# A change to a kernel

A Trainium2 kernel in Tile for eight cores. Each change is traced through the code before it is run; then its result is given, and at the end why.

## The inputs

From the reference program:

~~~python
kernel_name = 'mk_seq_preln_d2_jaxref_r8_9f8cfd'
~~~

The reference program's inputs, by name, type and shape, before any split over the cores:

~~~text
L0_attn_x: bfloat16 [4, 512, 256]
L0_attn_q_kernel: bfloat16 [16, 256, 128]
L0_attn_kv_kernel: bfloat16 [2, 8, 256, 128]
L0_attn_out_kernel: bfloat16 [16, 128, 256]
L0_attn_q_norm_scale: bfloat16 [128]
L0_attn_k_norm_scale: bfloat16 [128]
L0_ffn_gate_w: bfloat16 [16, 256]
L0_ffn_w1: bfloat16 [16, 352, 256]
L0_ffn_w2: bfloat16 [16, 256, 176]
L0_ffn_shared_w1: bfloat16 [704, 256]
L0_ffn_shared_w2: bfloat16 [256, 352]
L1_attn_Wq: bfloat16 [256, 256]
L1_attn_Wk: bfloat16 [256, 256]
L1_attn_Wv: bfloat16 [256, 256]
L1_attn_Wo: bfloat16 [256, 256]
L1_attn_bo: bfloat16 [256]
L1_ffn_w1: bfloat16 [1024, 256]
L1_ffn_b1: bfloat16 [1024]
L1_ffn_w2: bfloat16 [256, 1024]
L1_ffn_b2: bfloat16 [256]
~~~

## The kernel

This version passes the check below. Parts that the changes do not touch are left out, as marked.

~~~python
import math
import ml_dtypes
import numpy as np
from concourse import bass, mybir
from concourse.libnrt import get_dma_mask_from_physical, logical_to_physical_core_id
BF, F16, F32, I32 = mybir.dt.bfloat16, mybir.dt.float16, mybir.dt.float32, mybir.dt.int32
ACT = mybir.ActivationFunctionType
ALU = mybir.AluOpType
AX = mybir.AxisListType
POOL = mybir.EngineType.Pool
ALL = [list(range(8))]
CORES = ("core_a", "core_b", "hbm")
ATTN_SCALE = 0.08838834764831845
SET_EXP, SET_LN_EXP, SET_GELU, SET_SILU = 0, 6, 10, 18
SUM_LO, SUM_HI = 1e-30, 1e30
# ... lines 16 to 57 left out
def kernel(tc, ins, outs):
    nc = tc.nc
    ins = {k: v[:] for k, v in ins.items()}
    V, S, G, P, SY = nc.vector, nc.scalar, nc.gpsimd, nc.tensor, nc.sync
# ... lines 62 to 68 left out
    with contextlib.ExitStack() as st:
# ... lines 70 to 72 left out
        sp = st.enter_context(tc.sbuf_pool(name="small", bufs=4))
# ... lines 74 to 89 left out
        ident16, cosT, sinT = big16[:, 0:128], big16[:, 128:640], big16[:, 640:1152]
# ... lines 91 to 93 left out
        S.dma_start(out=big16[:, 0:128], in_=big16_d[:, 0:128])
# ... lines 95 to 97 left out
        SY.dma_start(out=xin[:, 0:2], in_=xdt[:, 0:2])
        SY.dma_start(out=xin[:, 2:4], in_=xdt[:, 2:4])
        SY.dma_start(out=wk[:], in_=kvd[0].rearrange("n (p k) h -> p n k h", k=2))
        SY.dma_start(out=wq[:], in_=ins["L0_attn_q_kernel"].rearrange("n (p k) h -> p n k h", k=2))
        SY.dma_start(out=big16[:, 128:1152], in_=big16_d[:, 128:1152])
        SY.dma_start(out=wv[:], in_=kvd[1].rearrange("n (p k) h -> p n k h", k=2))
        SY.dma_start(out=big[:, 0:512], in_=big_d[:, 0:512])
# ... lines 105 to 111 left out
        SY.dma_start(out=nat1[96:128, :, 2, :], in_=sw1[bass.ds(pid * 32, 32)])
# ... lines 113 to 119 left out
        SY.dma_start(out=nat2[:, :, 352:384], in_=sw2[:, :, bass.ds(pid * 32, 32)])
        f1n = T0([128, 256], BF, "f1n")
        SY.dma_start(out=f1n[:], in_=ins["L1_ffn_w1"])
        f2n = T0([128, 2, 128], BF, "f2n")
        SY.dma_start(out=f2n[:], in_=ins["L1_ffn_w2"].rearrange("(k p) f -> p k f", p=128))
        natc = T0([128, 2, 256], BF, "natc")
        SY.dma_start(out=natc[0:96], in_=sw1[256:352])
        natc2 = T0([128, 2, 96], BF, "natc2")
        SY.dma_start(out=natc2[:], in_=sw2[:, :, 256:352])
        gwn = T0([16, 256], BF, "gwn")
        SY.dma_start(out=gwn[:], in_=ins["L0_ffn_gate_w"])
        wo = T0([128, 8, 256], BF, "wo")
        SY.dma_start(out=wo[:], in_=ins["L0_attn_out_kernel"].rearrange("n h d -> h n d"))
        xown = T([128, 2, 256], BF, "xown")
        SY.dma_start(out=xown[:], in_=xd[bass.ds(half * 256, 256)].rearrange("(t p) d -> p t d", p=128))
        l1w = T([128, 4, 2, 256], BF, "l1w")
        for i, nm in enumerate(("L1_attn_Wq", "L1_attn_Wk", "L1_attn_Wv")):
            SY.dma_start(out=l1w[:, i], in_=ins[nm].rearrange("(p k) c -> p k c", k=2))
        SY.dma_start(out=l1w[:, 3], in_=ins["L1_attn_Wo"].rearrange("(k p) c -> p k c", p=128))
        SY.dma_start(out=big[:, 512:1024], in_=big_d[:, 512:1024])
        sel = T([128, 25 * 128], BF, "sel")
        brow = T([128, 1024], BF, "brow")
        ones1 = T([128, 256], BF, "ones1")
        G.memset(ones1[:], 1.0)
        onesf = T([128, 128], F32, "onesf")
# ... lines 145 to 155 left out
        SY.dma_start(out=sel[0:17, :], in_=sel_d[:, :])
        SY.dma_start(out=brow[0:1, :], in_=ins["L1_ffn_b1"].unsqueeze(0))
        bob2 = T([128, 2, 256], BF, "bob2")
        SY.dma_start(out=bob2[:, 0, :], in_=ins["L1_attn_bo"].unsqueeze(0).to_broadcast([128, 256]))
        SY.dma_start(out=bob2[:, 1, :], in_=ins["L1_ffn_b2"].unsqueeze(0).to_broadcast([128, 256]))
        va = T([128, 4, 4, 129], F16, "va")
        G.memset(va[:, :, :, 128:129], 1.0)
        every = T([128, 8, 2822], BF, "every")
# ... lines 164 to 176 left out
        thr = T([128, 2, 2], F32, "thr")
        x1 = T([128, 2, 256], F32, "x1")
        x2 = T([128, 2, 256], F32, "x2")
        xlT = T([128, 2, 256], F16, "xlT")
        xpT = T([128, 2, 256], F16, "xpT")
        with tc.psum_pool(name="ps0", bufs=1, reuse_waits="tile") as ps0, tc.sbuf_pool(name="w0", bufs=2, reuse_waits="tile") as wp:
            def pt(shape, dt, tag, bufs=1):
                return ps0.tile(shape, dt, name=tag, tag=tag, bufs=bufs)
# ... lines 185 to 196 left out
            def TB(e, i, c):
                col = (0, 1, 0, 2)[c]
                src = sinT if c >= 2 else cosT
# ... lines 200 to 204 left out
            def AR(e, n):
                for s in range(2):
                    if n < 2:
                        V.tensor_copy(wkr[:, n, s], wk[:, 2 * n : 2 * n + 2, :, 64 * s : 64 * s + 64].rearrange("p i k c -> p k i c"))
                    else:
                        n0 = 4 * ((n - 2) // 2) + n % 2
                        V.tensor_copy(wqr[:, n - 2, s], wq[:, n0 : n0 + 3 : 2, :, 64 * s : 64 * s + 64].rearrange("p i k c -> p k i c"))
            def PJ(e, n, s):
# ... lines 213 to 217 left out
            def CP(e, n, s):
                S.copy(first(("qs", n), [128, 2, 512], F16, 4)[:, s, :], tl["pj", n][:, s, :])
            def SQ(e, n, s):
# ... lines 221 to 227 left out
            def RU(e, n):
                gi, dst = rot(n)
                V.tensor_tensor(dst, tl["qs", n][:], tabs[:, gi, 0:2, :], op=ALU.mult)
            def RW(e, n):
                gi, dst = rot(n)
                for s in range(2):
                    V.tensor_tensor(first(("w", n), [128, 2, 512], F16, 4)[:, 1 - s, :], tl["qs", n][:, s, :], tabs[:, gi, 2 + s, :], op=ALU.mult)
            def RA(e, n):
                gi, dst = rot(n)
                V.tensor_tensor(dst, dst, tl["w", n][:], op=ALU.add)
            def SSK(e, n):
# ... lines 239 to 242 left out
            def RK(e, n):
# ... lines 244 to 246 left out
            def SS(e, n):
# ... lines 248 to 250 left out
            def LN(e, n):
                S.activation(tl["ss", n][:], tl["ss", n][:], ACT.Ln, bias=epst[:, 1:2])
            def EX(e, n):
                tl["r", n] = wp.tile([128, 512], F16, name="r", bufs=2)
                S.activation(tl["r", n][:], tl["ss", n][:], ACT.Exp, scale=-0.5)
            def QS(e, n):
                dst = qT[:, n - 2]
                V.tensor_tensor(dst, dst, tl["r", n][:].unsqueeze(1).to_broadcast([128, 2, 512]), op=ALU.mult)
            def VP(e, j):
# ... lines 260 to 262 left out
            def VC(e, j):
# ... lines 264 to 273 left out
            def WT(e, b):
# ... lines 275 to 277 left out
            def WC(e, b):
                n = len(blocks[8 * b : 8 * b + 8])
                S.copy(slot[:, b * 1024 : b * 1024 + n * 128], tl["wt", b][:, 0:n, :].rearrange("p a b -> p (a b)"))
            def LW(e):
# ... lines 282 to 289 left out
            def LC(e):
                tp = tl["lw"]
# ... lines 292 to 294 left out
            def WS(e, c):
# ... lines 296 to 304 left out
            def BC(e):
                with tc.collective(replica_groups=ALL, shared_outs=[every[:]], sems=1) as cc:
                    (recv,) = cc.sems
                    inc = cc.remote_dma_broadcast_einops(every[:], slot[:], remote_sem=recv, repeat="R p f -> S p R f")
                    cc.wait_inc(recv, inc, acquire=[every[:]])
            def SC(e, kp, j):
# ... lines 311 to 317 left out
            def XP(e, kp, j, i):
                nq = 256 if j < 3 else 128
                S.activation(PT[:, 2 * kp + i, j, :, 0:nq], tl["sc", kp, j][:, i, :, 0:nq], ACT.Exp, scale=rk[:, kp * 8 + j * 2 + i : kp * 8 + j * 2 + i + 1])
            def MK(e, kp, j, i):
# ... lines 322 to 324 left out
            def PV(e, kp, t, i):
# ... lines 326 to 331 left out
            def RC(e, kp, t, i):
                g = 2 * kp + i
                V.reciprocal(rca[:, t * 8 + 2 * g : t * 8 + 2 * g + 2], tl["o", t, g][:, :, 128])
            def EN(e, kp, t, i):
                g = 2 * kp + i
                rc = rca[:, t * 8 + 2 * g : t * 8 + 2 * g + 2]
                V.tensor_tensor(enc[:, t, 2 * g : 2 * g + 2, :], tl["o", t, g][:, :, 0:128], rc.unsqueeze(2).to_broadcast([128, 2, 128]), op=ALU.mult)
            def ET(e, a, t):
                tl["et", a, t] = pt([128, 4, 128], F16, "a", 4)
                for n in range(4):
                    P.transpose(tl["et", a, t][:, n, :], enc[:, t, 4 * a + n, :], ident16)
            def EC(e, a, t):
                (S.copy if e is S else V.tensor_copy)(enc[:, t, 4 * a : 4 * a + 4], tl["et", a, t][:])
            def OP(e, a, t):
# ... lines 346 to 348 left out
                else:
                    if t == 0:
                        tl["ops"] = pt([128, 4, 256], F32, "sc", 2)
# ... lines 352 to 354 left out
            def OC(e, t):
                (S.copy if e is S else V.tensor_copy)(partA[:, t, :], tl["op", t][:])
            def X0(e):
                V.tensor_tensor(x1[:], partA[:, bass.ds(vhalf * 2, 2), :], xown[:], op=ALU.add)
            def FL(e, c):
                if c == 0:
                    ok = sp.tile([128, 32], F32, name="ok")
                    V.tensor_scalar(ok[:], rca[:], SUM_HI, None, op0=ALU.is_le)
                    tl["cnt"] = sp.tile([128, 1], F32, name="cnt")
                    V.scalar_tensor_tensor(ok[:], rca[:], SUM_LO, ok[:], op0=ALU.is_ge, op1=ALU.mult)
                    V.tensor_reduce(tl["cnt"][:], ok[:], axis=AX.X, op=ALU.add)
                elif c == 1:
                    tl["fl"] = pt([1, 1], F32, "a", 4)
                    P.matmul(tl["fl"][:], lhsT=tl["cnt"][:], rhs=onesf[:, 0:1], start=True, stop=True)
                else:
                    tl["flag"] = sp.tile([1, 1], I32, name="fl")
                    V.tensor_scalar(tl["flag"][:], tl["fl"][:], 128.0 * 32 - 0.5, None, op0=ALU.is_lt)
            def SD(e):
                V.tensor_tensor(send[:], partA[:, bass.ds((1 - vhalf) * 2, 2), :], tl["ops"][:, bass.ds((1 - vhalf) * 2, 2), :], op=ALU.add)
# ... lines 374 to 402 stand in the diff
                def stats(t):
                    bs = sp.tile([128, 6], F32, name="bs")
                    V.bn_stats(bs[:], xin[:, t, :])
                    return bs
                def rsqrt(t):
                    S.activation(rs[:, t : t + 2], mv[:, t : t + 2, 1], ACT.Ln, bias=epst[:, 0:1])
                    S.activation(rs[:, t : t + 2], rs[:, t : t + 2], ACT.Exp, scale=-0.5)
                def apply(t):
                    V.tensor_scalar(xn[:, t, :], xin[:, t, :], mv[:, t, 0:1], rs[:, t : t + 1], op0=ALU.subtract, op1=ALU.mult)
                def turn(t0):
                    ps = pt([128, 2, 2, 128], F16, "a", 4)
                    for t in range(2):
                        for k in range(2):
                            P.transpose(ps[:, k, t, :], xn[:, t0 + t, k::2], ident16)
                    return ps
                vhalf = V.partition_id() % 2
                warm = pt([128, 2, 512], F32, "sc", 2)
                def keep_warm(n):
                    for i in range(n):
                        P.matmul(warm[:, 0, 0:256], lhsT=ones1[:, 0:128], rhs=ones1[:], start=True, stop=True)
                keep_warm(22)
                b = [stats(0), stats(1)]
# ... lines 425 to 427 left out
                b += [stats(2), stats(3)]
# ... lines 429 to 435 left out
                xt = xnT[:].rearrange("p k (t c) -> p k t c", c=128)
# ... lines 437 to 439 left out
                V.tensor_scalar(gqf[:, :, 2], gqf[:, :, 1], -1.0, None, op0=ALU.mult)
                keep_warm(4)
                tr2 = turn(2)
                V.tensor_copy(xt[:, :, 0:2, :], tr0[:])
                AR(V, first_pair)
                V.tensor_copy(xt[:, :, 2:4, :], tr2[:])
                keep_warm(5)
                engine = dict(S=S, V=V, G=G, P=P)
                for task in order:
                    name, eng = task.split(":")
# ... lines 450 to 454 left out
            with tc.If(flag != 0):
# ... lines 456 to 459 left out
                vf = va[:].rearrange("p j g h -> p j (g h)")
                ef = enc[:].rearrange("p t n h -> p t (n h)")
                with tc.For_i(0, 2, 1) as kp:
                    kk = xn[:].rearrange("p t d -> p (t d)").rearrange("p (s t) -> p s t", s=2)
                    V.tensor_copy(kk.rearrange("p s t -> p (s t)"), kf[:, bass.ds(kp * 1024, 1024)])
                    with tc.For_i(0, 2, 1) as h:
                        qq = xin[:].bitcast(F16).rearrange("p t d -> p (t d)").rearrange("p (s t) -> p s t", s=2)
                        V.tensor_copy(qq.rearrange("p s t -> p (s t)"), qf[:, bass.ds(kp * 2048 + h * 1024, 1024)])
                        for i in range(2):
                            b = slice(64 * i, 64 * i + 64)
                            for t in range(4):
# ... lines 471 to 473 left out
                                for c, j in enumerate(js):
                                    m0 = (t - j) * 128
                                    sc = pt([128, 128], F32, "a", 4)
# ... lines 477 to 480 left out
                                    V.tensor_tensor(ssb[:], ssb[:], negm2[:, 0, m0 : m0 + 128], op=ALU.add)
# ... lines 482 to 484 left out
                                mx = sp.tile([128, 1], F32, name="mx")
                                V.tensor_reduce(mx[:], sm[:, 0:n_, :], axis=AX.XY, op=ALU.max, negate=True)
                                pb = wp.tile([128, 2, 128], BF, name="pb", bufs=1)
                                S.activation(pb[:, 0:n_, :], sm[:, 0:n_, :], ACT.Exp, bias=mx[:])
                                o = pt([128, 129], F32, "a", 4)
                                for c, j in enumerate(js):
                                    st_ = pt([128, 128], BF, "a", 4)
                                    P.transpose(st_[:], pb[:, c, :], ident)
                                    pj = wp.tile([128, 128], BF, name="pj", bufs=1)
                                    V.tensor_copy(pj[:], st_[:])
                                    P.matmul(o[:], lhsT=pj[:], rhs=vf[:, j, bass.ds(kp * 258 + 129 * i, 129)], start=c == 0, stop=c == n_ - 1)
                                rr = sp.tile([128, 1], F32, name="rr")
                                V.reciprocal(rr[:], o[:, 128:129])
                                V.tensor_scalar(ef[:, t, bass.ds(kp * 512 + h * 128 + 256 * i, 128)], o[:, 0:128], rr[:], None, op0=ALU.mult)
                part = wq[:, 0:4].bitcast(F16).rearrange("p n k h -> p n (k h)")
                encs = wk[:].bitcast(F16).rearrange("p n k h -> p (n k) h")
                eff = enc[:].rearrange("p t n h -> p (t n h)")
                pf = part.rearrange("p t d -> p (t d)")
                with tc.For_i(0, 4, 1) as t:
                    et = pt([128, 8, 128], F16, "a", 4)
                    for n in range(8):
                        P.transpose(et[:, n, :], eff[:, bass.ds(t * 1024 + 128 * n, 128)], ident16)
# ... lines 507 to 509 left out
                        P.matmul(ops[:], lhsT=encs[:, n, :], rhs=wo[:, n, :], start=n == 0, stop=n == 7)
                    V.tensor_copy(pf[:, bass.ds(t * 256, 256)], ops[:])
                po = part.rearrange("p t d -> p (t d)")
                V.tensor_copy(send[:].rearrange("p t d -> p (t d)"), po[:, bass.ds((1 - vhalf) * 512, 512)])
                V.tensor_tensor(x1[:], part[:, bass.ds(vhalf * 2, 2), :], xown[:], op=ALU.add)
                V.memset(ops4[:], 0.0)
            V.tensor_tensor(x1[:], x1[:], ops4[:, bass.ds(vhalf * 2, 2), :], op=ALU.add)
        for i in range(2):
            G.tensor_copy(wpad[:, i, :, :, 0:16], l1w[:, i].rearrange("p k (n c) -> p k n c", c=16))
        def pair_exchange(dst, src_of, stream):
            with tc.collective(replica_groups=ALL, shared_outs=[dst[:]], sems=1, stream=stream) as cc:
                (recv,) = cc.sems
                for arm in tc.SwitchCoreId(n=128, engines=[POOL]):
                    rank = arm.logical % 8
                    to = _peer(arm, rank ^ 1)
                    cc.remote_dma(dst[:], src_of(rank), remote_sem=recv, **to)
# ... lines 526 to 531 stand in the diff
            xm = T([128, 2, 256], F16, "xm")
            xmT = T([128, 2, 256], F16, "xmT")
            comb = T([128, 2, 17], BF, "comb")
            G.memset(comb[:, :, 16:17], 1.0)
            combT = T([128, 256], BF, "combT")
            G.memset(combT[:], 0.0)
            lgs = T([128, 2, 16], F32, "lgs")
            m8 = T([128, 2, 8], F32, "m8")
            ex = T([128, 2, 16], F32, "ex")
            th = T([128, 2, 16], F32, "th")
            sm = T([128, 2], F32, "esum")
            held = {}
            def block(i):
                return 128 if i < 24 else 96
            def gate_up(i):
                r, j = divmod(i, 3)
                n = block(i)
                gu = pt([128, 2, 256], F32, "gu", 3)
                for g in range(2):
                    for k in range(2):
                        if i < 24:
                            c0 = ((j * 2 + g) * 2 + k) * 128
                            w = every[:, r, c0 : c0 + 128]
# ... lines 555 to 560 left out
            def hidden(i, gu, sg):
                n = block(i)
                held[i] = wp.tile([128, 256], BF, name="hh", bufs=7)
                V.tensor_tensor(held[i][0:n], gu[0:n, 1, :], sg[0:n], op=ALU.mult)
            def down(i):
# ... lines 566 to 570 left out
                V.tensor_tensor(ac[0:n], cb[0:n], held[i][0:n], op=ALU.mult)
                return ac
            def add_out(i, ac):
                r, j = divmod(i, 3)
                n = block(i)
                w2 = every[:, r, 1536 + 256 * j : 1792 + 256 * j] if i < 24 else w2c[0:96, :]
                for t in range(2):
                    P.matmul(y[t][:], lhsT=ac[0:n, 128 * t : 128 * t + 128], rhs=w2, start=i == 0, stop=i == 24)
            with tc.manual_schedule(engines={mybir.EngineType.PE, mybir.EngineType.Activation, mybir.EngineType.DVE}):
                warm = pt([128, 256], F32, "gu", 3)
                def keep_warm(n):
                    for i in range(n):
                        P.matmul(warm[:], lhsT=ones1[:, 0:128], rhs=ones1[:], start=True, stop=True)
# ... lines 584 to 588 left out
                for t in range(2):
                    bs = sp.tile([128, 6], F32, name="bs")
# ... lines 591 to 598 left out
                for t in range(2):
                    xt = pt([128, 2, 128], F16, f"y{t}")
# ... lines 601 to 611 left out
                V.tensor_tensor(th[:], lgs[:], m8[:, :, 0:1].to_broadcast([128, 2, 16]), op=ALU.subtract)
                first = [gate_up(0)]
                S.activation(th[:], th[:], ACT.Tanh, scale=0.5)
                first += [gate_up(1), gate_up(2)]
                V.tensor_scalar(ex[:], th[:], -1.0, 1.0, op0=ALU.mult, op1=ALU.add)
                V.reciprocal(ex[:], ex[:])
                hidden(0, *first[0])
                V.scalar_tensor_tensor(ex[:], th[:], 1.0, ex[:], op0=ALU.add, op1=ALU.mult)
                V.tensor_tensor(th[:], lgs[:], m8[:, :, 5:6].to_broadcast([128, 2, 16]), op=ALU.is_ge)
                V.tensor_reduce(sm[:], ex[:], axis=AX.X, op=ALU.add)
                hidden(1, *first[1])
                V.reciprocal(sm[:], sm[:])
                G.tensor_tensor(ex[:], ex[:], th[:], op=ALU.mult)
                G.tensor_tensor(comb[:, :, 0:16], ex[:], sm[:].unsqueeze(2).to_broadcast([128, 2, 16]), op=ALU.mult)
# ... lines 626 to 631 left out
                S.copy(combT[0:17, :], ct[:].rearrange("p t c -> p (t c)"))
                hidden(4, *gu4)
                y = [pt([128, 256], F32, f"y{t}") for t in range(2)]
                fsum = sp.tile([128, 2], F32, name="fsum")
                V.tensor_reduce(fsum[:], every[:, :, 2816:2822].rearrange("p r (c i) -> p i r c", i=2), axis=AX.XY, op=ALU.add)
                done = 0
                queue = []
                for i in range(5, 25):
                    gu = gate_up(i)
                    n = 1 if i < 9 or i - done < 3 else 2
                    queue.append((done, down(done)))
                    done += 1
                    hidden(i, *gu)
                    if n == 2:
                        queue.append((done, down(done)))
                        done += 1
                    while len(queue) > 1:
                        add_out(*queue.pop(0))
                    if i == 8:
                        fs = pt([128, 2], F32, "misc")
                        P.matmul(fs[:], lhsT=onesf[:], rhs=fsum[:], start=True, stop=True)
# ... lines 653 to 658 stand in the diff
                    add_out(*queue.pop(0))
# ... lines 660 to 686 stand in the diff
            xf = T2([128, 2, 256], F16, "xf")
# ... lines 688 to 703 stand in the diff
                S.activation(r, r, ACT.Exp, scale=-0.5)
# ... lines 705 to 724 stand in the diff
                    for k in range(2):
                        P.matmul(ps[:, t, :], lhsT=src[:, k, 128 * t : 128 * t + 128], rhs=l1w[:, 2, k, :], start=k == 0, stop=k == 1)
                V.tensor_copy(v1a[:, 2 * s : 2 * s + 2, :, 0:16], ps[:].rearrange("p t (n c) -> p t n c", c=16))
# ... lines 728 to 734 stand in the diff
                        jt = 2 * c + jj
                        P.matmul(sc[:, a, jj, :], lhsT=k1T[b0 : b0 + 32, hg, 128 * jt : 128 * jt + 128], rhs=q1T[b0 : b0 + 32, hg, :], start=True, stop=True)
# ... lines 737 to 776 stand in the diff
                        for k in range(2):
# ... lines 778 to 862 stand in the diff
                            V.tensor_reduce(mx[:], sf, axis=AX.X, op=ALU.max)
# ... lines 864 to 881 stand in the diff
                ffn_up(1)
                ffn_down(0)
                ffn_down(1)
        od = outs[0].rearrange("b t d -> (b t) d").rearrange("(r t p) d -> t p r d", p=128, t=2)
        for t in range(2):
            with tc.collective(replica_groups=ALL, shared_outs=[gath[:, t]], sems=1, stream=f"out{t}") as cc:
                (recv,) = cc.sems
                for arm in tc.SwitchCoreId(n=128, engines=[POOL]):
                    rank = arm.logical % 8
                    if rank:
                        cc.remote_dma(gath[:, t, rank], outb[:, t], remote_sem=recv, **_peer(arm, 0))
                    else:
                        cc.wait_entry_barrier(synchronizes=[])
                        me = logical_to_physical_core_id(arm.logical)
                        total = 0
# ... lines 897 to 899 left out
                        cc.wait_inc(recv, total, acquire=[gath[:, t]])
            S.dma_start(out=od[t, :, 0], in_=outb[:, t])
            SY.dma_start(out=od[t, :, 1:8], in_=gath[:, t, 1:8])
~~~

## The check

Each version is built for the chip and then run in the instruction-level simulator with its race detector on. The run must end, and the outputs must be finite and agree with the reference within bounds. A version can fail by a data race, a semaphore race, a deadlock, NaN or inf, wrong values, a read of memory that it has not written, or a refusal by the build. The simulator fills memory that was never written with NaN and refuses most reads of bytes that still belong to an earlier tile. Tile gives a tile its slot at its first write; tiles of one tag take their slots in the order in which the code first writes them, while other ready work may be reordered; a deadlock over slots is found when the kernel is built. The race detector takes semaphore waits and drains, with what follows from them, as order. Queue order serves between TensorE's matmuls and transposes, except in the row-tile case below; on another engine it does not order a compute instruction's write after an earlier compute instruction's read, whatever the distance. It also counts as data races, when nothing orders them, two engines on one PSUM bank and 32-partition quadrant, reads included; two matmuls from different row tiles of one tiling mode into one bank and quadrant; and two Pool instructions in which different Q7 cores both read or both write the same 16 partitions, the cores being counted from each operand's start partition. A wait on an engine's compute instruction covers its earlier compute instructions. Most reads of SBUF or PSUM bytes last written under another tensor's name are refused, padding included.

## Change 1, to the kernel above

~~~diff
--- before.py
+++ after.py
@@ -374,29 +374,29 @@
             fns = dict(TB=TB, AR=AR, PJ=PJ, CP=CP, SQ=SQ, RU=RU, RW=RW, RA=RA, SSK=SSK, RK=RK, SS=SS, LN=LN, EX=EX, QS=QS, VP=VP, VC=VC, WT=WT)
             fns.update(WC=WC, LW=LW, LC=LC, WS=WS, BC=BC, SC=SC, XP=XP, MK=MK, PV=PV, RC=RC, EN=EN, ET=ET, EC=EC, OP=OP, OC=OC, X0=X0, FL=FL, SD=SD)
             order = """
-                AR,4:V TB,1,1:S TB,1,2:S PJ,4,0:P AR,5:V AR,3:V TB,0,3:G TB,1,0:V CP,4,0:S SQ,4,0:G PJ,5,0:P
-                CP,5,0:S SQ,5,0:G AR,2:V AR,1:V TB,0,0:V TB,0,1:V TB,0,2:V PJ,4,1:P CP,4,1:S RW,4:V RU,4:V
-                RA,4:V VP,0:P VC,0:S SQ,4,1:G WS,0:V PJ,5,1:P CP,5,1:S RU,5:V SQ,5,1:G PJ,3,0:P CP,3,0:S
-                WS,1:G PJ,3,1:P CP,3,1:S RU,3:V SQ,3,0:G RW,3:V RA,3:V WT,0:P WC,0:S PJ,1,0:P CP,1,0:S
-                PJ,1,1:P CP,1,1:S RU,1:V SQ,1,1:G AR,0:V WT,1:P WC,1:S TB,1,3:V RW,1:V WT,2:P WC,2:S BC:G
-                PJ,2,0:P PJ,2,1:P CP,2,0:S CP,2,1:S RW,2:V SQ,2,1:G SS,5:P LN,5:S RU,2:V SQ,1,0:S RW,5:V
-                RA,5:V PJ,0,0:P PJ,0,1:P CP,0,1:S RA,1:V EX,5:S SS,4:P LN,4:S EX,4:S SSK,1:P VP,1:P VC,1:S
-                SQ,2,0:G SS,2:P LN,2:S EX,2:S QS,4:V SQ,3,1:G SS,3:P LN,3:S EX,3:S RA,2:V QS,5:V SC,1,3:P
-                QS,3:V CP,0,0:S RW,0:V SC,1,0:P SQ,0,0:G RU,0:V RA,0:V RK,1:S XP,1,3,1:S XP,1,3,0:S XP,1,0,1:S
-                MK,1,3,0:G XP,1,0,0:S MK,1,3,1:G SC,1,2:P XP,1,2,1:S MK,1,0,1:V SC,1,1:P XP,1,2,0:S MK,1,0,0:V
-                PV,1,0,0:P RC,1,0,0:V XP,1,1,0:S XP,1,1,1:S EN,1,0,0:V VP,2:P VP,3:P VC,3:S PV,1,0,1:P
-                SQ,0,1:G SSK,0:P QS,2:V SC,0,1:P SC,0,0:P MK,1,2,0:V MK,1,1,1:G MK,1,1,0:V MK,1,2,1:G
-                RC,1,0,1:V EN,1,0,1:V VC,2:S PV,1,3,0:P RC,1,3,0:V EN,1,3,0:V ET,1,0:P EC,1,0:V PV,1,1,1:P
-                RC,1,1,1:V EN,1,1,1:V RK,0:S XP,0,1,0:S XP,0,0,1:S PV,1,2,0:P PV,1,2,1:P MK,0,0,1:V RC,1,2,0:V
-                PV,1,1,0:P RC,1,2,1:V EN,1,2,1:V MK,0,1,0:G PV,0,0,1:P RC,0,0,1:V EN,0,0,1:V XP,0,0,0:S
-                MK,0,0,0:G XP,0,1,1:S SC,0,3:P XP,0,3,0:S MK,0,3,0:G SC,0,2:P XP,0,2,0:S MK,0,2,0:G XP,0,2,1:S
-                MK,0,2,1:G RC,1,1,0:V EN,1,1,0:V EN,1,2,0:V PV,0,0,0:P PV,0,1,0:P ET,1,1:P EC,1,1:S ET,1,2:P
-                EC,1,2:S RC,0,0,0:V EN,0,0,0:V ET,0,0:P RC,0,1,0:V EN,0,1,0:V PV,1,3,1:P RC,1,3,1:V PV,0,2,0:P
-                RC,0,2,0:V EN,0,2,0:V PV,0,3,0:P XP,0,3,1:S MK,0,3,1:G MK,0,1,1:V OP,1,0:P OP,1,1:P EN,1,3,1:V
-                RC,0,3,0:V EN,0,3,0:V EC,0,0:S PV,0,1,1:P PV,0,3,1:P RC,0,1,1:V PV,0,2,1:P OP,0,0:P EN,0,1,1:V
-                ET,0,1:P EC,0,1:S RC,0,3,1:V EN,0,3,1:V ET,0,3:P RC,0,2,1:V EN,0,2,1:V ET,0,2:P FL,0:V
-                EC,0,2:V EC,0,3:V OC,0:S FL,1:P FL,2:V OP,0,1:P OC,1:V ET,1,3:P EC,1,3:S OP,0,3:P OC,3:S
-                OP,0,2:P OC,2:S X0:V LW:P LC:V OP,1,2:P OP,1,3:P SD:V
+                AR,4:V AR,5:V TB,0,2:V TB,0,0:G AR,2:V TB,1,0:S PJ,4,0:P TB,1,1:S TB,1,2:V CP,4,0:S SQ,4,0:G
+                PJ,5,0:P CP,5,0:S PJ,4,1:P CP,4,1:S SQ,4,1:G TB,0,3:V SQ,5,0:G PJ,5,1:P CP,5,1:S VP,0:P VC,0:S
+                AR,1:V AR,0:V AR,3:V PJ,3,0:P PJ,3,1:P CP,3,0:S SQ,3,0:G CP,3,1:S RW,4:V WT,2:P WC,2:S WT,0:P
+                WC,0:S WT,1:P WC,1:S WS,0:V WS,1:G BC:G RW,3:V SQ,5,1:G SS,4:P LN,4:S RW,5:V PJ,2,0:P PJ,2,1:P
+                CP,2,1:S SQ,2,1:G CP,2,0:S SQ,2,0:G TB,0,1:V RU,5:V RU,3:V RU,4:V RA,4:V RU,2:V TB,1,3:V
+                EX,4:S QS,4:V PJ,1,0:P CP,1,0:S PJ,1,1:P CP,1,1:S RW,1:V RU,1:V RA,1:V SS,5:P LN,5:S PJ,0,0:P
+                PJ,0,1:P SQ,1,1:S CP,0,0:S EX,5:S SQ,1,0:G VP,1:P SS,2:P LN,2:S SSK,1:P RK,1:S SQ,3,1:G SS,3:P
+                RA,5:V QS,5:V SC,1,3:P VC,1:S CP,0,1:S RW,0:V SC,1,0:P RU,0:V RA,0:V SQ,0,1:G LN,3:S EX,3:S
+                SQ,0,0:G RW,2:V RA,2:V XP,1,3,0:S MK,1,3,0:V RA,3:V QS,3:V XP,1,3,1:S MK,1,3,1:G XP,1,0,1:S
+                VP,2:P VC,2:S XP,1,0,0:S SC,1,2:P XP,1,2,1:S SC,1,1:P EX,2:S QS,2:V VP,3:P MK,1,0,1:G
+                PV,1,0,1:P RC,1,0,1:V EN,1,0,1:V SSK,0:P MK,1,0,0:G PV,1,0,0:P RC,1,0,0:V EN,1,0,0:V
+                XP,1,2,0:S MK,1,2,0:G SC,0,1:P XP,1,1,0:S MK,1,1,0:V XP,1,1,1:S SC,0,0:P MK,1,1,1:V MK,1,2,1:G
+                VC,3:S PV,1,3,0:P ET,1,0:P RC,1,3,0:V EN,1,3,0:V EC,1,0:V RK,0:S XP,0,0,1:S MK,0,0,1:V
+                XP,0,1,0:S MK,0,1,0:G XP,0,1,1:S PV,1,1,1:P XP,0,0,0:S RC,1,1,1:V EN,1,1,1:V PV,1,1,0:P
+                RC,1,1,0:V PV,1,2,1:P MK,0,0,0:G PV,1,2,0:P SC,0,2:P XP,0,2,1:S XP,0,2,0:S MK,0,2,0:G
+                PV,0,0,1:P OP,1,0:P RC,1,2,0:V EN,1,2,0:V EN,1,1,0:V ET,1,1:P EC,1,1:S RC,1,2,1:V EN,1,2,1:V
+                ET,1,2:P EC,1,2:S PV,0,0,0:P SC,0,3:P XP,0,3,0:S RC,0,0,1:V EN,0,0,1:V PV,0,1,0:P MK,0,1,1:V
+                PV,0,1,1:P RC,0,0,0:V EN,0,0,0:V ET,0,0:P RC,0,1,0:V EN,0,1,0:V MK,0,3,0:G RC,0,1,1:V
+                EN,0,1,1:V PV,1,3,1:P RC,1,3,1:V OP,1,1:P XP,0,3,1:S MK,0,3,1:V EN,1,3,1:V PV,0,3,0:P
+                PV,0,2,0:P RC,0,3,0:V EN,0,3,0:V RC,0,2,0:V EN,0,2,0:V MK,0,2,1:G EC,0,0:S OP,0,0:P OC,0:S
+                PV,0,2,1:P RC,0,2,1:V PV,0,3,1:P ET,0,1:P OP,1,2:P RC,0,3,1:V EN,0,3,1:V ET,0,3:P EC,0,1:S
+                EN,0,2,1:V ET,0,2:P FL,0:V OP,0,1:P FL,1:P EC,0,2:V OC,1:V FL,2:V EC,0,3:S OP,0,3:P OP,0,2:P
+                OC,3:S OC,2:V X0:V ET,1,3:P EC,1,3:S LW:P LC:V OP,1,3:P SD:V
             """.split()
             first_pair = int(next(w for w in order if w.startswith("PJ"))[3])
             with tc.manual_schedule(engines={mybir.EngineType.PE, mybir.EngineType.Activation, mybir.EngineType.DVE}):
@@ -526,6 +526,25 @@
                     cc.wait_inc(recv, bin(to["dma_engine_mask"]).count("1"), acquire=[dst[:]])
         pair_exchange(prec, lambda rank: send[:], "x0")
         p0cm.__exit__(None, None, None)
+        p2 = st.enter_context(tc.sbuf_pool(name="l1", bufs=1, reuse_waits="tile"))
+        def T2(shape, dt, name):
+            return p2.tile(shape, dt, name=name)
+        fq = T2([128, 2, 8, 256], BF, "fq")
+        gath = T2([128, 2, 8, 256], BF, "gath")
+        G.memset(gath[:], 0.0)
+        fneg = T2([128, 2, 8, 256], BF, "fneg")
+        x3 = T2([128, 2, 256], F32, "x3")
+        x2b = T2([128, 2, 256], F32, "x2b")
+        x3b = T2([128, 2, 256], F32, "x3b")
+        v1a = T2([128, 4, 16, 32], F16, "v1a")
+        G.memset(v1a[:], 0.0)
+        G.memset(v1a[:, :, :, 16:17], 1.0)
+        ones16 = T2([128, 32], F16, "ones16")
+        G.memset(ones16[:], 1.0)
+        wop = T2([128, 4, 256], BF, "wop")
+        G.memset(wop[:], 0.0)
+        for a in range(4):
+            SY.dma_start(out=wop[32 * a : 32 * a + 16], in_=ins["L1_attn_Wo"].rearrange("(g a c) d -> a c g d", g=4, a=4)[a])
         with tc.psum_pool(name="ps1", bufs=1, reuse_waits="tile") as ps1, tc.sbuf_pool(name="w1", bufs=3, reuse_waits="tile") as wp:
             def pt(shape, dt, tag, bufs=1):
                 return ps1.tile(shape, dt, name=tag, tag=tag, bufs=bufs)
@@ -653,6 +672,11 @@
                         V.tensor_scalar(thr[:, :, 0], fs[:], 1.0 / 262144.0, 1e-8, op0=ALU.mult, op1=ALU.max)
                         V.tensor_scalar(thr[:, :, 1], thr[:, :, 0], -0.5, None, op0=ALU.mult)
                         V.tensor_scalar(thr[:, :, 0], thr[:, :, 0], 0.5, None, op0=ALU.mult)
+                        for c in range(2):
+                            G.tensor_scalar(fneg[:, c], every[:, :, 2304 + 256 * c : 2560 + 256 * c], thr[:, c, 1:2], None, op0=ALU.is_lt)
+                    if i in (12, 16):
+                        c = i // 16
+                        V.tensor_scalar(fq[:, c], every[:, :, 2304 + 256 * c : 2560 + 256 * c], thr[:, c, 0:1], None, op0=ALU.is_gt)
                 while done < 25:
                     queue.append((done, down(done)))
                     done += 1
@@ -660,27 +684,11 @@
                 while queue:
                     add_out(*queue.pop(0))
                 act_table(SET_LN_EXP)
-                for t in range(2):
-                    V.tensor_tensor(x2[:, t, :], x1[:, t, :], y[t][:], op=ALU.add)
-        p2 = st.enter_context(tc.sbuf_pool(name="l1", bufs=1, reuse_waits="tile"))
-        def T2(shape, dt, name):
-            return p2.tile(shape, dt, name=name)
-        fq = T2([128, 2, 8, 256], BF, "fq")
-        gath = T2([128, 2, 8, 256], BF, "gath")
-        G.memset(gath[:], 0.0)
-        fneg = T2([128, 2, 8, 256], BF, "fneg")
-        x3 = T2([128, 2, 256], F32, "x3")
-        x2b = T2([128, 2, 256], F32, "x2b")
-        x3b = T2([128, 2, 256], F32, "x3b")
-        v1a = T2([128, 4, 16, 17], F16, "v1a")
-        G.memset(v1a[:, :, :, 16:17], 1.0)
-        for i in range(2):
-            G.tensor_scalar(fneg[:, i], every[:, :, 2304 + 256 * i : 2560 + 256 * i], thr[:, i, 1:2], None, op0=ALU.is_lt)
         with tc.psum_pool(name="ps2", bufs=1, reuse_waits="tile") as ps2, tc.sbuf_pool(name="w2", bufs=3, reuse_waits="tile") as wp:
             def pt(shape, dt, tag, bufs=1):
                 return ps2.tile(shape, dt, name=tag, tag=tag, bufs=bufs)
             def keep_warm(n):
-                warm = pt([128, 256], F32, "sc", 3)
+                warm = pt([128, 256], F32, "sc", 2)
                 for i in range(n):
                     P.matmul(warm[:], lhsT=ones1[:, 0:128], rhs=ones1[:], start=True, stop=True)
             xl = T2([128, 2, 256], F16, "xl")
@@ -688,16 +696,18 @@
             xfT = T2([128, 2, 256], F16, "xfT")
             q1T = T2([128, 4, 256], F16, "q1T")
             k1T = T2([128, 4, 512], F16, "k1T")
-            o1 = T2([128, 2, 16, 16], F16, "o1")
-            o1T = T2([128, 2, 2, 128], F16, "o1T")
+            oT = T2([128, 4, 256], F16, "oT")
+            rcT = T2([128, 4, 256], F32, "rcT")
+            okT = T2([128, 4, 2, 256], BF, "okT")
             hT = T2([128, 8, 256], BF, "hT")
             outb = T2([128, 2, 256], BF, "outb")
-            rc1 = T2([128, 2, 16], F32, "rc1")
             mv = T2([128, 2, 2, 2], F32, "mv2")
             rs = T2([128, 2, 2], F32, "rs2")
-            def norm_stats(c, t, src):
+            def stats(src):
                 bs = sp.tile([128, 6], F32, name="bs")
                 V.bn_stats(bs[:], src)
+                return bs
+            def aggregate(c, t, bs):
                 V.bn_aggr(mv[:, c, t, :], bs[:])
                 r = rs[:, c, t : t + 1]
                 S.activation(r, mv[:, c, t, 1:2], ACT.Ln, bias=epst[:, 0:1])
@@ -705,20 +715,21 @@
             def norm_apply(c, t, src, dst):
                 V.tensor_scalar(dst, src, mv[:, c, t, 0:1], rs[:, c, t : t + 1], op0=ALU.subtract, op1=ALU.mult)
             def norm_turn(t, src, dstT, copy):
-                xt = pt([128, 2, 128], F16, f"o{t}")
+                xt = pt([128, 2, 128], F16, "og", 2)
                 for k in range(2):
                     P.transpose(xt[:, k, :], src[:, k::2], ident16)
                 copy(dstT, xt[:])
-            npj = [0]
             def pj_bank():
-                npj[0] += 1
-                return pt([128, 2, 256], F32, f"o{npj[0] % 2}")
-            def project(i, h, src, dst, copy):
+                return pt([128, 2, 256], F32, "og", 2)
+            def project(i, h, src, dst, copy, split=False):
                 ps = pj_bank()
                 for a in range(2):
                     for k in range(2):
                         P.matmul(ps[:, a, :], lhsT=wpad[:, i, k, 8 * h + 4 * a : 8 * h + 4 * a + 4, :], rhs=src[:, k, :], start=k == 0, stop=k == 1)
-                copy(dst[:, 2 * h : 2 * h + 2, :], ps[:])
+                    if split:
+                        copy(dst[:, 2 * h + a, :], ps[:, a, :])
+                if not split:
+                    copy(dst[:, 2 * h : 2 * h + 2, :], ps[:])
             def values(s, src):
                 ps = pj_bank()
                 for t in range(2):
@@ -728,7 +739,7 @@
             pts = {}
             def probs(hp, c):
                 hg, i0 = divmod(2 * hp, 4)
-                sc = pt([128, 2, 2, 256], F32, "sc", 3)
+                sc = pt([128, 2, 2, 256], F32, "sc", 2)
                 for jj in range(2):
                     for a in range(2):
                         b0 = 32 * (i0 + a)
@@ -737,40 +748,47 @@
                 pe = wp.tile([128, 2, 2, 256], BF, name="pe", bufs=11)
                 S.activation(pe[:], sc[:], ACT.Exp, scale=0.25)
                 pts[hp, c] = pe
-            ob = [None, None]
-            def weighted(hp):
-                for a in range(2):
-                    n = 2 * hp + a
-                    for t in range(2):
-                        for jt in range(4):
-                            P.matmul(ob[t][:, n, :], lhsT=pts[hp, jt // 2][:, a, jt % 2, 128 * t : 128 * t + 128], rhs=v1a[:, jt, n, :], start=jt == 0, stop=jt == 3)
-            def normalise(n0, n1):
-                for t in range(2):
-                    V.reciprocal(rc1[:, t, n0:n1], ob[t][:, n0:n1, 16])
-                for t in range(2):
-                    V.tensor_tensor(o1[:, t, n0:n1], ob[t][:, n0:n1, 0:16], rc1[:, t, n0:n1].unsqueeze(2).to_broadcast([128, n1 - n0, 16]), op=ALU.mult)
-            def finish(flag_ops):
-                flag_ops(0)
-                for t in range(2):
-                    tp = pt([128, 2, 128], F16, f"o{t}")
-                    for k in range(2):
-                        P.transpose(tp[:, k, :], o1[:, t].rearrange("p n c -> p (n c)")[:, 128 * k : 128 * k + 128], ident16)
-                    V.tensor_copy(o1T[:, :, t, :], tp[:])
-                for t in range(2):
-                    ps = pt([128, 256], F32, f"o{t}")
-                    for k in range(2):
-                        P.matmul(ps[:], lhsT=o1T[:, k, t, :], rhs=l1w[:, 3, k, :], start=k == 0, stop=k == 1)
-                    V.tensor_tensor(x3[:, t, :], x2b[:, t, :], ps[:], op=ALU.add)
+            def open_group():
+                return pt([128, 2, 512], F32, "og", 2)
+            def weighted(og, g, hps, jts, which):
+                for w in which:
+                    for jt in jts:
+                        for hp in hps:
+                            for a in range(2):
+                                n = 2 * hp + a
+                                b = 32 * (n % 4)
+                                lhsT = ones16[:] if w else v1a[:, jt, n, :]
+                                P.matmul(og[b : b + 32, w, 0:256], lhsT=lhsT, rhs=pts[hp, jt // 2][:, a, jt % 2, :], start=jt == 0, stop=jt == 3)
+            def normalise(og, g, eng):
+                if eng is V:
+                    V.reciprocal(rcT[:, g, :], og[:, 1, 0:256])
+                else:
+                    S.activation(rcT[:, g, :], og[:, 1, 0:256], ACT.Ln)
+                    S.activation(rcT[:, g, :], rcT[:, g, :], ACT.Exp, scale=-1.0)
+                V.tensor_tensor(oT[:, g, :], og[:, 0, 0:256], rcT[:, g, :], op=ALU.mult)
+            def check_range(g):
+                G.tensor_scalar(okT[:, g, 0, :], rcT[:, g, :], SUM_LO, None, op0=ALU.is_ge)
+                G.tensor_scalar(okT[:, g, 1, :], rcT[:, g, :], SUM_HI, None, op0=ALU.is_le)
+            def out_proj(ps, gs):
+                for t in range(2):
+                    for g in gs:
+                        P.matmul(ps[:, t, 0:256], lhsT=oT[:, g, 128 * t : 128 * t + 128], rhs=wop[:, g, :], start=g == 0, stop=g == 3)
+            def finish(ps):
+                bs = []
+                for t in range(2):
+                    V.tensor_tensor(x3[:, t, :], x2b[:, t, :], ps[:, t, 0:256], op=ALU.add)
                     G.tensor_tensor(x3b[:, t, :], x3[:, t, :], bob2[:, 1, :], op=ALU.add)
-                    norm_stats(1, t, x3[:, t, :])
-                    flag_ops(1 + t)
+                    if t:
+                        aggregate(1, 0, bs[0])
+                    bs.append(stats(x3[:, t, :]))
+                aggregate(1, 1, bs[1])
                 for t in range(2):
                     norm_apply(1, t, x3[:, t, :], xf[:, t, :])
                 for t in range(2):
                     norm_turn(t, xf[:, t, :], xfT[:, :, 128 * t : 128 * t + 128], V.tensor_copy)
             def ffn_up(t):
                 tt = slice(128 * t, 128 * t + 128)
-                hp = pt([128, 8, 128], F32, "sc", 3)
+                hp = pt([128, 8, 128], F32, "sc", 2)
                 for q in range(2):
                     for r in range(4 * q, 4 * q + 4):
                         P.matmul(hp[:, r, :], lhsT=brow[:, 128 * r : 128 * r + 128], rhs=ones1[:, 0:128], start=True, stop=False)
@@ -778,85 +796,107 @@
                             P.matmul(hp[:, r, :], lhsT=fq[:, 0, r, 128 * k : 128 * k + 128], rhs=xfT[:, k, tt], start=False, stop=k == 1)
                     S.activation(hT[:, 4 * q : 4 * q + 4, tt], hp[:, 4 * q : 4 * q + 4], ACT.Gelu)
             def ffn_down(t):
-                yp = pt([128, 256], F32, f"o{t}")
+                yp = pt([128, 256], F32, "og", 2)
                 for r in range(8):
                     P.matmul(yp[:], lhsT=hT[:, r, 128 * t : 128 * t + 128], rhs=fq[:, 1, r, :], start=r == 0, stop=r == 7)
                 V.tensor_tensor(outb[:, t, :], x3b[:, t, :], yp[:], op=ALU.add)
-            fl1 = {}
-            def flag_ops(c):
-                if c == 0:
-                    rcp = rc1[:].rearrange("p t n -> p (t n)")
-                    ok = sp.tile([128, 32], F32, name="ok")
-                    V.tensor_scalar(ok[:], rcp, SUM_HI, None, op0=ALU.is_le)
-                    fl1["cnt"] = sp.tile([128, 1], F32, name="cnt")
-                    V.scalar_tensor_tensor(ok[:], rcp, SUM_LO, ok[:], op0=ALU.is_ge, op1=ALU.mult)
-                    V.tensor_reduce(fl1["cnt"][:], ok[:], axis=AX.X, op=ALU.add)
-                elif c == 1:
-                    ps = pt([1, 1], F32, "sc", 3)
-                    P.matmul(ps[:], lhsT=fl1["cnt"][:], rhs=onesf[:, 0:1], start=True, stop=True)
-                    fl1["f"] = sp.tile([1, 1], I32, name="fl")
-                    V.tensor_scalar(fl1["f"][:], ps[:], 128.0 * 32 - 0.5, None, op0=ALU.is_lt)
             ENG3 = {mybir.EngineType.PE, mybir.EngineType.Activation, mybir.EngineType.DVE}
             with tc.manual_schedule(engines=ENG3):
-                keep_warm(20)
-                for t in range(2):
-                    norm_stats(0, t, x2[:, t, :])
+                keep_warm(14)
+                bs = []
+                for t in range(2):
+                    V.tensor_tensor(x2[:, t, :], x1[:, t, :], y[t][:], op=ALU.add)
+                    if t:
+                        aggregate(0, 0, bs[0])
+                    bs.append(stats(x2[:, t, :]))
+                aggregate(0, 1, bs[1])
                 for t in range(2):
                     norm_apply(0, t, x2[:, t, :], xl[:, t, :])
                 for t in range(2):
                     norm_turn(t, xl[:, t, :], xlT[:, :, 128 * t : 128 * t + 128], (V.tensor_copy, S.copy)[t])
                     keep_warm(2)
             pair_exchange(xpT, lambda rank: xlT[:], "x1")
+            for t in range(2):
+                G.tensor_tensor(x2b[:, t, :], x2[:, t, :], bob2[:, 0, :], op=ALU.add)
             with tc.manual_schedule(engines=ENG3):
-                project(1, 0, xlT, k1T[:, :, 0:256], S.copy)
-                project(0, 0, xlT, q1T, V.tensor_copy)
-                for hp in range(3):
-                    probs(hp, 0)
+                project(1, 0, xlT, k1T[:, :, 0:256], S.copy, True)
+                project(0, 0, xlT, q1T, V.tensor_copy, True)
+                probs(0, 0)
+                probs(1, 0)
+                values(0, xlT)
+                probs(2, 0)
+                project(1, 0, xpT, k1T[:, :, 256:512], V.tensor_copy)
+                probs(3, 0)
+                values(1, xpT)
+                probs(0, 1)
                 project(0, 1, xlT, q1T, V.tensor_copy)
                 project(1, 1, xlT, k1T[:, :, 0:256], V.tensor_copy)
-                probs(3, 0)
-                values(0, xlT)
+                probs(1, 1)
+                project(1, 1, xpT, k1T[:, :, 256:512], V.tensor_copy)
+                probs(2, 1)
+                og = open_group()
+                weighted(og, 0, (0, 1), range(4), (1, 0))
+                normalise(og, 0, V)
+                check_range(0)
+                probs(3, 1)
                 probs(4, 0)
-                project(1, 0, xpT, k1T[:, :, 256:512], V.tensor_copy)
+                V.tensor_tensor(fq[:, 0], fq[:, 0], fneg[:, 0], op=ALU.subtract)
+                og = open_group()
+                weighted(og, 1, (2, 3), range(4), (1, 0))
+                normalise(og, 1, V)
+                check_range(1)
                 probs(5, 0)
-                project(1, 1, xpT, k1T[:, :, 256:512], V.tensor_copy)
-                values(1, xpT)
+                keep_warm(3)
+                probs(4, 1)
+                keep_warm(3)
+                probs(5, 1)
+                V.tensor_tensor(fq[:, 1], fq[:, 1], fneg[:, 1], op=ALU.subtract)
+                og = open_group()
+                weighted(og, 2, (4, 5), range(2), (1, 0))
                 probs(6, 0)
                 probs(7, 0)
-                for i in range(2):
-                    V.tensor_scalar(fq[:, i], every[:, :, 2304 + 256 * i : 2560 + 256 * i], thr[:, i, 0:1], None, op0=ALU.is_gt)
-                for i in range(2):
-                    V.tensor_tensor(fq[:, i], fq[:, i], fneg[:, i], op=ALU.subtract)
-                for t in range(2):
-                    V.tensor_tensor(x2b[:, t, :], x2[:, t, :], bob2[:, 0, :], op=ALU.add)
-                    ob[t] = pt([128, 16, 17], F32, f"o{t}")
-                for hp in range(3):
-                    probs(hp, 1)
-                for hp in range(8):
-                    if hp + 3 < 8:
-                        probs(hp + 3, 1)
-                    weighted(hp)
-                    if hp == 6:
-                        normalise(0, 14)
-                normalise(14, 16)
-                keep_warm(6)
-                finish(flag_ops)
+                weighted(og, 2, (4, 5), range(2, 4), (1, 0))
+                normalise(og, 2, V)
+                check_range(2)
+                probs(6, 1)
+                og = open_group()
+                weighted(og, 3, (6, 7), range(2), (1, 0))
+                probs(7, 1)
+                keep_warm(3)
+                ps = open_group()
+                out_proj(ps, range(3))
+                weighted(og, 3, (6,), range(2, 4), (1, 0))
+                keep_warm(3)
+                weighted(og, 3, (7,), range(2, 4), (1, 0))
+                normalise(og, 3, S)
+                check_range(3)
+                keep_warm(8)
+                out_proj(ps, (3,))
+                keep_warm(8)
+                finish(ps)
                 act_table(SET_GELU)
-                keep_warm(2)
-                flag1 = nc.values_load(fl1["f"][:], min_val=0, max_val=1)
+                fps = pt([1, 512], F32, "sc", 2)
+                for g in range(4):
+                    P.matmul(fps[:], lhsT=ones1[:, 0:1], rhs=okT[:, g].rearrange("p a t -> p (a t)"), start=g == 0, stop=g == 3)
+                fls = sp.tile([1, 2], F32, name="fls")
+                V.tensor_reduce(fls[:, 0:1], fps[:], axis=AX.X, op=ALU.add)
+                fli = sp.tile([1, 1], I32, name="fl")
+                V.tensor_scalar(fli[:], fls[:, 0:1], 256.0 * 1024 - 0.5, None, op0=ALU.is_lt)
+                flag1 = nc.values_load(fli[:], min_val=0, max_val=1)
             with tc.If(flag1 != 0):
                 act_table(SET_LN_EXP)
                 qf = q1T[:].rearrange("p g t -> p (g t)")
                 kf = k1T[:].rearrange("p g t -> p (g t)")
                 vf = v1a[:].rearrange("p j n c -> p j (n c)")
-                of = o1[:].rearrange("p t n c -> p t (n c)")
+                o1 = rcT[:].bitcast(F16).rearrange("p g t -> p (g t)").rearrange("p (t c) -> p t c", t=2)
+                V.memset(o1, 0.0)
                 with tc.For_i(0, 4, 1) as hg:
                     qk = wp.tile([128, 768], F16, name="qk", bufs=1)
                     V.tensor_copy(qk[:, 0:256], qf[:, bass.ds(hg * 256, 256)])
                     V.tensor_copy(qk[:, 256:768], kf[:, bass.ds(hg * 512, 512)])
                     for i in range(4):
                         for t in range(2):
-                            s = pt([128, 2, 2, 256], F32, "sc", 3)
+                            s = pt([128, 2, 2, 256], F32, "sc", 2)
                             sf = s[:, 0].rearrange("p a b -> p (a b)")
                             P.matmul(sf, lhsT=qk[32 * i : 32 * i + 32, 128 * t : 128 * t + 128], rhs=qk[32 * i : 32 * i + 32, 256:768], start=True, stop=True)
                             mx = sp.tile([128, 1], F32, name="mx")
@@ -864,18 +904,25 @@
                             V.tensor_scalar(mx[:], mx[:], -0.25, None, op0=ALU.mult)
                             pb = wp.tile([128, 512], BF, name="pb1", bufs=1)
                             S.activation(pb[:], sf, ACT.Exp, scale=0.25, bias=mx[:])
-                            tp = pt([128, 4, 128], BF, "o1")
+                            tp = pt([128, 4, 128], BF, "og", 2)
                             for jt in range(4):
                                 P.transpose(tp[:, jt, :], pb[:, 128 * jt : 128 * jt + 128], ident)
                             pj = wp.tile([128, 4, 128], BF, name="pj1", bufs=1)
                             V.tensor_copy(pj[:], tp[:])
-                            o = pt([128, 17], F32, "o0")
+                            o = pt([128, 17], F32, "og", 2)
                             for jt in range(4):
-                                P.matmul(o[:], lhsT=pj[:, jt, :], rhs=vf[:, jt, bass.ds(hg * 68 + 17 * i, 17)], start=jt == 0, stop=jt == 3)
+                                P.matmul(o[:], lhsT=pj[:, jt, :], rhs=vf[:, jt, bass.ds(hg * 128 + 32 * i, 17)], start=jt == 0, stop=jt == 3)
                             rr = sp.tile([128, 1], F32, name="rr")
                             V.reciprocal(rr[:], o[:, 16:17])
-                            V.tensor_scalar(of[:, t, bass.ds(hg * 64 + 16 * i, 16)], o[:, 0:16], rr[:], None, op0=ALU.mult)
-                finish(lambda c: None)
+                            V.tensor_scalar(o1[:, t, bass.ds(hg * 128 + 32 * i, 16)], o[:, 0:16], rr[:], None, op0=ALU.mult)
+                for t in range(2):
+                    tp = pt([128, 4, 128], F16, "og", 2)
+                    for g in range(4):
+                        P.transpose(tp[:, g, :], o1[:, t, 128 * g : 128 * g + 128], ident16)
+                    V.tensor_copy(oT[:, :, 128 * t : 128 * t + 128], tp[:])
+                ps = open_group()
+                out_proj(ps, range(4))
+                finish(ps)
                 act_table(SET_GELU)
             with tc.manual_schedule(engines=ENG3):
                 ffn_up(0)
~~~

### Trace

1. Hunks in order.
 - `order`: same task kinds re-sequenced; touches PSUM tags "sc" (2) and "a" (4), `qs`/`w` tiles, `enc`, `PT`, `slot`.
 - `p2` pool opened before `ps1`; `v1a` widened to 32 columns and zeroed; new `ones16`, `wop` (four DMAs).
 - `fneg` moved to i == 8, still on Pool; `fq` at i 12 and 16.
 - `x2` add moved out of the `ps1` block; `warm` to "sc" 2.
 - New `oT`, `rcT`, `okT`; `o1`, `o1T`, `rc1` removed; tags `o0`/`o1` become "og" 2.
 - `weighted`, `normalise`, `finish` rewritten, `check_range`, `out_proj` new: transposed attention output.
 - `flag_ops` replaced by an `okT` matmul; fallback writes `o1` as a view of `rcT`.

2. Order, data. Does each use follow its producer? RW,4 follows TB,0,2 and TB,0,3; RU,5 directly follows TB,0,1, with TB,0,0 earlier; RW,1 follows TB,1,3 and RU,1 follows TB,1,0 and TB,1,1. SC,1,3 follows QS,4, QS,5 and RA,1; SC,0,1 follows QS,2, QS,3 and RA,0. BC follows WT/WC 0 to 2 and both WS. There are sixteen each of XP, MK and PV. PV,1,3,0 has MK,1,2,0 and MK,1,3,0 before it; PV,0,1,1 has MK,0,1,1 just before; PV,0,3,1 has MK,0,2,1 and MK,0,3,1. FL,0 follows all sixteen RC, and ET,0,3 follows EN,0,3,0 and EN,0,3,1. Nothing is missing.

3. Order, "sc" slots. The new point is OP,1,0, which takes `tl["ops"]` before SC,0,3. Do two slots suffice? SC,0,2 takes the slot of SC,0,1 (XP,0,1,0 and XP,0,1,1 precede it on ACT). `ops` takes that of SC,0,0 (XP,0,0,1 and XP,0,0,0 precede). SC,0,3 then needs SC,0,2 gone, and XP,0,2,1 and XP,0,2,0 precede it. `ops` stays past SD, to the `x1` add after the If. No cycle.

4. Order, "a" slots, taking the unprinted VP, WT, SS, PV and OP tiles as "a" tiles. The tightest place is PV,1,1,0, PV,1,2,1, PV,1,2,0, PV,0,0,1: four live. Next is ET,1,1, after EN,1,2,0 and EN,1,1,0 on DVE, which wait on no later PE task. At FL,1 the live tiles are ET,0,3, ET,0,2, OP,0,1 and `fl`, again four; OP,0,3 follows EC and OC tasks that free them. It fits.

5. `qs` and `w`, four each. `qs` first writes run 4,5,3,2,1,0: CP,1,0 and CP,0,0 need two freed slots, and the RU, RW and SQ tasks of 4 and 5 all stand before CP,1,0. `w` runs 4,3,5,1,0,2: RW,0 reuses 4; RW,2 comes before RA,3, so 3 is still live, but RA,1 and RA,5 have freed their tiles. Slots come from a free pool, so RW,2 has one. The helper `first` is left out.

6. `v1a`, `ones16`, `wop`. Column 16 of `v1a` is 1, columns 17 to 31 are 0, and `values` writes 0:16. `wop` is zeroed, then rows 32a to 32a+15 are loaded; "(g a c) d -> a c g d" puts head 4g+a at group g, quadrant a. Tile orders memset before DMA. The dtype is that of the `l1w` load from the same input, so no cast on the Sync queue.

7. `fneg`, `fq`, `thr`. At i == 8 the three `thr` writes precede the Pool reads of `thr[:, c, 1:2]`; every operand is in SBUF. `c = i // 16` gives 0 at 12 and 1 at 16. The later subtractions each come after both producers. Closed.

8. The moved read of `y`. `V.tensor_tensor(x2[:, t, :], x1[:, t, :], y[t][:], op=ALU.add)` now stands inside the `ps2` block, after `ps1` has closed, and `keep_warm(14)` is traced before it. Can `warm` overwrite `y`? `ps2` uses 2 x 2 banks for "sc" and 2 x 2 for "og", all eight, so some tile overlays `y`. A release is generated per tile and depends on all of its accessors, the late add included. A matmul overlaying `y` therefore waits for the add. Does the add wait on that matmul? It needs only `x1` and the `add_out` matmuls, earlier on PE. There is no cycle. Whether the builder objects to a tile used after its pool closes is not printed; the per-tile release speaks for acceptance. This stays the main uncertainty.

9. `weighted`. For g=0: hp 0, a 0 gives n=0, b=0; hp 1, a 1 gives n=3, b=96. For g=3: hp 7, a 1 gives n=15, b=96. Does interleaving four accumulations in a bank lose sums? The Trainium skill's PSUM page says `first_mm` clears the bank only in the 32-partition quadrants written, and groups in different quadrants are independent. M is exactly 32, and w selects banks 0 and 1. K is 128, so no differing row tiles arise; column tiles may share a bank. start falls at jt 0 and stop at jt 3, the split calls included.

10. Probabilities. g=0 needs hp 0,1 with c 0,1: all four are issued before. g=1 has probs(3,1) before it. g=2's first half needs only c=0 of 4 and 5; the second half follows probs(4,1) and probs(5,1). For g=3, probs(7,1) precedes the jt 2,3 halves. `pe` has 11 buffers: seven are live before og0 frees four, so it never fills.

11. "og" slots. og2 is freed by `normalise(og, 2, V)` before og3 and `ps` are both needed, so `ps` takes a free slot while og3 is live. The first `xt` takes og3's slot; the second waits for the two x3 adds, which precede it. `ps[:, t, 0:256]` puts t in its own bank, so the group left open from g=2 to g=3 is not cleared by the other t.

12. `project(..., True)` copies `ps[:, 0, :]` before the matmuls of a=1 in the same 2 KiB bank. Is that a PE/ACT bank race? Tile serialises a same-bank pair of two engines within one tensor, so the a=1 matmul waits. The later start clears bits, not data.

13. `normalise` and operands. `ones16` yields the sum in all 32 rows, so no reciprocal of zero arises in padding; row 16 of `oT` is 1 and meets a zero row of `wop`. DVE takes one PSUM input (`og`) and `rcT` from SBUF. On the S path Ln and Exp are in the LN_EXP set already active. Pool reads only SBUF in `check_range`.

14. The flag. okT holds 128 x 4 x 512 = 262144 ones when all is in range; 256.0 * 1024 - 0.5 is just below, so the count agrees. `fps` is [1,512] F32, one bank. `fls[:, 1]` is never read.

15. Fallback. `rcT` bitcast gives 2048 F16, t=2 by 1024; the highest index is 3*128+96+16=496. It is memset first, under its own tensor. `hg * 128 + 32 * i` reaches 497 of 512 in `vf`. The transpose of 128 columns restores row 32i+c, matching `wop`.

16. `finish`: bs[0] is aggregated after the second add, bs[1] afterwards; both statistics precede `norm_apply`. `x2b` is written on Pool before the x3 adds. Space: `p2` grows by some 11 KiB, and unprinted pools prevent a total.

17. Weighing: data, slots, banks and counts all close. The riskiest access is the read of `y` after `ps1` closes; it closes on the release that depends on all accessors. A pass is expected, with a build refusal as the main alternative.

Verdict before the run: it passes the check (chance of passing: 70 in 100).

### Result

The version passed the check.

## Why change 1 passed

A near version read memory that it had not written, or went out of bounds:

~~~text
concourse.bass_interp.WorkerFailure: Worker process crashed during simulation: 1 (exit code 1), 7 (exit code 1), 8 (exit code 1)
Worker 1 raised RuntimeError: Attempt to read data for sbuf tensor x2_192 (id: 49) accessed memory that's uninitialized
(The other workers' errors are in this exception's `raised`, and on stderr.)
~~~

From that version to this one:

~~~diff
--- before.py
+++ after.py
@@ -685,6 +685,4 @@
                     add_out(*queue.pop(0))
                 act_table(SET_LN_EXP)
-        for t in range(2):
-            G.tensor_tensor(x2b[:, t, :], x2[:, t, :], bob2[:, 0, :], op=ALU.add)
         with tc.psum_pool(name="ps2", bufs=1, reuse_waits="tile") as ps2, tc.sbuf_pool(name="w2", bufs=3, reuse_waits="tile") as wp:
             def pt(shape, dt, tag, bufs=1):
@@ -819,4 +817,6 @@
                     keep_warm(2)
             pair_exchange(xpT, lambda rank: xlT[:], "x1")
+            for t in range(2):
+                G.tensor_tensor(x2b[:, t, :], x2[:, t, :], bob2[:, 0, :], op=ALU.add)
             with tc.manual_schedule(engines=ENG3):
                 project(1, 0, xlT, k1T[:, :, 0:256], S.copy, True)
~~~

The change moves the only write of `x2` out of the `ps1` block: `V.tensor_tensor(x2[:, t, :], x1[:, t, :], y[t][:], op=ALU.add)` now stands in the `ps2` block's first scheduled section, after `keep_warm(14)`. Every reader of `x2` must therefore be written after that point. The reader most easily left behind is the Pool add of `bob2[:, 0, :]`.

In the near version `G.tensor_tensor(x2b[:, t, :], x2[:, t, :], bob2[:, 0, :], op=ALU.add)` stood straight after `act_table(SET_LN_EXP)`, ahead of the `x2` writes. Tile derives read-after-write from the traced order, so an earlier read has no producer to wait for. The message says this: a read of `x2_192` "accessed memory that's uninitialized". It names no instruction, but the place of this add is the only difference between the two versions, and with the add after the writes the run passed.

Here the same two lines follow `pair_exchange(xpT, lambda rank: xlT[:], "x1")`, after both `x2` writes, and before `finish` reads `x2b`. The rule comes from the message, the check's text and Tile's tracking of dependencies.

The other late access, `y[t]` read after `ps1` closes, also ran clean: each tile's release depends on all of its accessors.

The trace in hindsight. The forecast was right. Step 8 followed the moved add but asked only about `y`; step 16 names the write that mattered, "`x2b` is written on Pool before the x3 adds", yet never sets its read of `x2` against the moved write of `x2`. Step 17 ranked `y` riskiest, while the near run failed on `x2`.

Step 10 holds, "seven are live before og0 frees four": before the first `weighted`, probs (0..3, 0) and (0..2, 1) are seven, and hp 0 and 1 supply the four that it frees. Counted in code order, at most five are live after that, so 11 suffices. Two numbers of the trace are loose, without effect on the verdict: in step 15, 496 is the end of the slice, so the highest index is 495, and in step 16 the printed tiles of `p2` grow by about 11.8 KiB.

Step 4 and step 5 rest on left-out tiles and `first`; step 8 guessed at the builder. The pass settles acceptance of the late `y` read and the slots, in the simulator; not run on a chip.

To carry over. When a tile's only write moves later in the code, list every reader of that tile on every engine, Pool included, and check that each is still written after the new place of the write.
